# A change to a kernel

A Trainium2 kernel in raw Bass. Each change is traced through the code before it is run; then its result is given, and at the end why.

## The inputs

From the reference program:

~~~python
kernel_name = 'mk_adj_resnorm_d4_adj_r2_9172c1'
~~~

The reference program's inputs, by name, type and shape:

~~~text
x: float32 [4096, 128]
adj: float32 [4096, 4096]
L0_gnn_kernel: float32 [128, 128]
L0_gnn_bias: float32 [128]
L0_gnn_beta: float32 [4096]
L1_gnn_W1: float32 [128, 20]
L1_gnn_b1: float32 [20]
L1_gnn_W2: float32 [20, 20]
L1_gnn_b2: float32 [20]
L1_gnn_W3: float32 [20, 128]
L1_gnn_b3: float32 [128]
L2_gnn_W: float32 [128, 128]
L2_gnn_b: float32 [128]
L3_gnn_W_l: float32 [128, 128]
L3_gnn_W_r: float32 [128, 128]
L3_gnn_W_h: float32 [128, 128]
L3_gnn_W_g: float32 [128, 128]
L3_gnn_gamma: float32 [1]
~~~

## The kernel

This version passes the check below. Parts that the changes do not touch are left out, as marked.

~~~python
from contextlib import ExitStack
import numpy as np
from collections import namedtuple
import concourse.bass as bass
from concourse import mybir
F32 = mybir.dt.float32
F32R = mybir.dt.float32r
ALU = mybir.AluOpType
ACT = mybir.ActivationFunctionType
AX_X = mybir.AxisListType.X
P = 128
N = 4096
D = 128
H = 20
NB = N // P
CB = 4
CW = CB * P
NC = NB // CB
GB = 2
NG = NB // GB
TW = GB * CW
NSWEEP = 6
NARROW = (1, 2, 3)
FLAT = (0, 1, 2, 3)
S4, S5 = 4, 5
NSUM = NG - 1
RAW = 8
HL = 4
XP = 4
EPS = 1e-5
SQRT_GUARD = 1e-8
GQ = N // CW
KP = NB // 2
PW = 2 * CW
NT = GQ * KP
SUB_AT = 18
EXP_AT = 19
LAG = 21
RING = 22
SPLIT = tuple(range(1, KP, 2))
NSPLIT = len(SPLIT)
STAGES = {
    "xb": (0, 3, 4, 5), "bx": (0,), "xw": (0, 3, 4), "at": range(6), "sq": (0,),
    "h1": (1, 2), "dinv0": (0,), "deg": (0,), "inv": (0,), "dg2": (0,), "t1": (0, 3, 4),
    "resid": (0, 3, 4), "b3": (3,), "lb": (3,), "bst": (0, 3, 4), "agg": (0, 3, 4), "var": (0, 3, 4), "std": (0, 3, 4),
    "rc": (0, 3, 4), "rstd": (0, 3, 4), "norm": (0, 3, 4), "xt": (0, 3), "ht": (5,), "uw": (0, 1, 2),
    "vw": (3,), "xfin": (5,), "mm1": range(6), "rr": (0,), "mm2": (1, 2), "tx": (0, 3), "mu": (0, 3),
}
def done(stage, s, r):
    return r + (1 + NC * sum(q < s for q in STAGES[stage]))
ORDER = (tuple(range(NC)), tuple(reversed(range(NC))), tuple(range(NC)), tuple(reversed(range(NC))))
AHEAD = (1, 2, 2)
LATE = 1
KEPT = tuple((c, c + 1) if c + 1 < NC else (c, c - 1) for c in range(NC))
Item = namedtuple("Item", "d h kept fused seq")
def row(s, r):
    return ORDER[s][r] if s in FLAT else r
def joined(s, c, d):
    return s < len(AHEAD) and used(s, c, d) and ORDER[s].index(c) - ORDER[s].index(d) >= AHEAD[s]
def used(s, c, d):
    return s == 0 or not joined(s - 1, c, d)
def held(s, c, d):
    return d in KEPT[c] and not (s == 0 and c == LATE)
def order_of(s, c):
    mine = [d for d in range(NC) if used(s, c, d)]
    if s == 0:
        last = [d for d in mine if c > 0 and d in KEPT[c] and d != c - 1] + [d for d in mine if d == c - 1]
    else:
        last = [d for d in (c + 1, c - 1, c) if d in mine and d in KEPT[c]]
        if s == 1:
            mine.reverse()
    return [d for d in mine if d not in last] + last
def plan():
    items, seq = {}, 0
    for s in FLAT:
        for r, c in enumerate(ORDER[s]):
            here = []
            for d in order_of(s, c):
                for h in range(CB // GB):
                    streamed = not held(s, c, d)
                    here.append(Item(d, h, not streamed, joined(s, c, d), seq if streamed else None))
                    seq += streamed
            items[s, r] = here
    return items, seq
ITEMS, T_WIDE = plan()
STORES = [(s, r) for s in FLAT for r in range(NC) if any(i.fused for i in ITEMS[s, r])]
def stored(s, c):
    return STORES.index((s, ORDER[s].index(c))) + 1 if (s, ORDER[s].index(c)) in STORES else 0
def same_bank(s, r):
    return max((n + 1 for n, (q, t) in enumerate(STORES) if (q, t) < (s, r) and t % 2 == r % 2), default=0)
def build(nc, adj_s, x_dram, beta_in, ident_in, comb_in, w, out):
    with ExitStack() as ctx:
        def sb(name, shape, dt=F32, on=ctx):
            return on.enter_context(nc.sbuf_tensor(name, shape, dt))
        def bank(name):
            return ctx.enter_context(nc.psum_tensor(name, [P, CW], F32))
        ident = sb("ident", [P, P])
        comb = sb("comb", [P, P])
        ones_f = sb("ones_f", [P, P])
        k0 = sb("k0", [P, D])
        w1 = sb("w1", [P, H])
        w2 = sb("w2", [H, H])
        w3 = sb("w3", [P, D])
        w_l2 = sb("w_l2", [P, D])
        w_q, w_k, w_h, w_g = (sb(n, [P, D]) for n in ("w_q", "w_k", "w_h", "w_g"))
        bias0 = sb("bias0", [P, D])
        bias3, bias_l2 = sb("bias3", [P, D]), sb("bias_l2", [P, D])
        b1, b2 = sb("b1", [H, 1]), sb("b2", [H, 1])
        gamma = sb("gamma", [P, 1])
        beta = sb("beta", [P, NB])
        dinv = sb("dinv", [P, NB])
        sq, deg, inv, dg2 = (sb(n, [P, CB]) for n in ("sq", "deg", "inv", "dg2"))
        stats = sb("stats", [P, CB, 6])
        mv = sb("mv", [P, CB, 2])
        ve, std, rstd, nmr = (sb(n, [P, CB]) for n in ("ve", "std", "rstd", "nmr"))
        mv_all = sb("mv_all", [P, NB * 2])
        w_mean = sb("w_mean", [P, 1])
        ones_d = sb("ones_d", [P, 1])
        x = sb("x", [P, NB * D])
        with ExitStack() as narrow:
            kept_v = sb("kept_v", [P, 4, TW], F32, narrow)
        v = sb("v", [P, NB * D])
        with ExitStack() as narrow:
            h_a = sb("h_a", [P, NB * H], F32, narrow)
        o_s = sb("o_s", [P, CW])
        o_s_rest = sb("o_s_rest", [P, NB * H - CW])
        with ExitStack() as narrow:
            kept_x = sb("kept_x", [P, 4, TW], F32, narrow)
        xf = sb("xf", [P, NB * D])
        with ExitStack() as swp:
            with ExitStack() as narrow:
                kept_s = sb("kept_s", [P, 4, TW], F32, narrow)
            st_hi = sb("st_hi", [P, NB * D], F32R, swp)
            with ExitStack() as narrow:
                kept_l = sb("kept_l", [P, 4, TW], F32, narrow)
            st_lo = sb("st_lo", [P, NB * D], F32R, swp)
            raw = sb("raw", [P, RAW, TW], F32, swp)
            with ExitStack() as narrow:
                kept_t = sb("kept_t", [P, 8, TW], F32, narrow)
            t_hi = sb("t_hi", [P, HL, TW], F32R, swp)
            t_lo = sb("t_lo", [P, HL, TW], F32R, swp)
            kept_e = sb("kept_e", [P, 4, TW], F32, swp)
            with ExitStack() as early:
                x0 = sb("x0", [P, NB * D], F32, early)
            kept_late = sb("kept_late", [P, 4, TW], F32, swp)
            sums = sb("sums", [P, NC, CW], F32, swp)
            at = sb("at", [P, CW], F32, swp)
            xb = sb("xb", [P, CW], F32, swp)
            xt = sb("xt", [P, CW], F32, swp)
            xs = sb("xs", [P, CW], F32, swp)
            xn = sb("xn", [P, CW], F32, swp)
            bx = sb("bx", [P, CW], F32, swp)
            rsum = sb("rsum", [P, TW], F32, swp)
        with ExitStack() as att:
            k_hi = sb("k_hi", [P, N - CW], F32R, att)
            k_lo = sb("k_lo", [P, N - CW], F32R, att)
            p_hi = sb("p_hi", [P, 2, PW], F32R, att)
            v_hi = sb("v_hi", [P, NSPLIT, 2 * D], F32R, att)
            v_lo = sb("v_lo", [P, NSPLIT, 2 * D], F32R, att)
            peak = sb("peak", [P, PW], F32, att)
            folded_peak = sb("folded_peak", [P, CW], F32, att)
            with ExitStack() as plain:
                ring = sb("ring", [P, RING, PW], F32, plain)
            ring_lo = sb("ring_lo", [P, RING, PW], F32R, att)
            bt = sb("bt", [P, CW], F32, att)
            q_hi = sb("q_hi", [P, 2, CW], F32R, att)
            q_lo = sb("q_lo", [P, 2, CW], F32R, att)
            k0_hi = sb("k0_hi", [P, CW], F32R, att)
            k0_lo = sb("k0_lo", [P, CW], F32R, att)
            m4, lrec, lg = (sb(n, [P, CB], F32, att) for n in ("m4", "lrec", "lg"))
            stats_a = sb("stats_a", [P, CB, 6], F32, att)
            mv_a = sb("mv_a", [P, CB, 2], F32, att)
            ve_a, std_a, rstd_a, nmr_a = (sb(n, [P, NB], F32, att) for n in ("ve_a", "std_a", "rstd_a", "nmr_a"))
        h_b = rsum[:, 0:NB * H]
        w_t = bx
        w_qk, w_hg = k0, w_l2
        acc01 = ctx.enter_context(nc.psum_tensor("acc01", [P, PW], F32))
        acc = [acc01[:, 0:CW], acc01[:, CW:PW]]
        rs01 = ctx.enter_context(nc.psum_tensor("rs01", [P, PW], F32))
        e0, e1 = bank("e0"), bank("e1")
        e23 = ctx.enter_context(nc.psum_tensor("e23", [P, PW], F32))
        e2, e3 = e23[:, 0:CW], e23[:, CW:PW]
        ahead = [rs01[:, 0:CW], rs01[:, CW:PW]]
        free_banks = (e0, e1)
        def sem(name):
            return ctx.enter_context(nc.semaphore(name))
        past_wait = sem("past_wait")
        const_in, memset_done, out_done = sem("const_in"), sem("memset_done"), sem("out_done")
        x_in = [sem(f"x_in{i}") for i in range(XP)]
        raw_in = [sem(f"raw_in{i}") for i in range(RAW)]
        res_in, x_all = sem("res_in"), sem("x_all")
        row0_in = [sem(f"row0_in{i}") for i in range(4)]
        sums_done = sem("sums_done")
        hi_done, lo_done, pe_tile, pe_acc, sum_done = sem("hi_done"), sem("lo_done"), sem("pe_tile"), sem("pe_acc"), sem("sum_done")
        st_hi_done, st_lo_done = sem("st_hi_done"), sem("st_lo_done")
        late_in = sem("late_in")
        S = {k: sem(f"s_{k}") for k in STAGES}
        (wt_mm, wt_done, wt_mean, wt_scaled, wt_centred, qk_mm, qk_done, q_mm, q_hi_done,
         q_lo_done, k_hi_done, k_lo_done, v1_done, vh_done, vl_done, s_mm, s_copied, s_maxed,
         folded, mt_mm, m4_done, diag_done, row_mm, subbed, exped, ph_done, pl_done, pv_mm,
         bt_done, out_mm, lrec_done, lg_done, o1_done, o2_done, sa_done, ga_done, mva_done, fin_ve,
         fin_std, fin_rc, fin_nmr, fin_x, fin_xa, fin_xp, l_mm) = (sem(n) for n in (
            "wt_mm wt_done wt_mean wt_scaled wt_centred qk_mm qk_done q_mm q_hi_done "
            "q_lo_done k_hi_done k_lo_done v1_done vh_done vl_done s_mm s_copied s_maxed "
            "folded mt_mm m4_done diag_done row_mm subbed exped ph_done pl_done pv_mm "
            "bt_done out_mm lrec_done lg_done o1_done o2_done sa_done ga_done mva_done fin_ve "
            "fin_std fin_rc fin_nmr fin_x fin_xa fin_xp l_mm").split())
        def cols(t, c, width=CW):
            return t[:, c * width:(c + 1) * width] if isinstance(c, int) else t[:, bass.ds(c * width, width)]
        def blocks(ap, n=CB):
            return ap.rearrange("p (b f) -> p b f", b=n)
        def spread(ap, n=CB, width=D):
            return ap.unsqueeze(2).broadcast_to([P, n, width])
        def over_blocks(ap, n=CB):
            return ap.unsqueeze(1).broadcast_to([P, n, D])
        def chunks(eng, step):
            for s in range(NSWEEP):
                if s in FLAT:
                    for c in range(NC):
                        step(s, c, c % 2)
                    continue
                step(s, 0, 0)
                step(s, 1, 1)
                with eng.Fori(0, (NC - 2) // 2) as i:
                    step(s, i * 2 + 2, 0)
                    step(s, i * 2 + 3, 1)
        def first(c):
            return isinstance(c, int) and c == 0
        def before(s, c):
            return (s - 1, NC - 1) if first(c) else (s, c - 1)
        def wide_no(s, c, g):
            return c * NG + ((s - S4) * NC * NG + g)
        def tile_no(s, c, g):
            return T_WIDE + wide_no(s, c, g)
        def group_no(s, c, g):
            return NG - 1 - g if s == S4 and first(c) else g
        def slot_no(s, c, g):
            return (T_WIDE + g) % RAW
        def landed(s, c, g):
            return c * (16 * NG // RAW) + 16 * ((T_WIDE + (s - S4) * NC * NG + g) // RAW + 1)
        def wait_slot(sp, s, c, g):
            if s == S4 and first(c) and g < RAW:
                sp.wait_ge(pe_tile, T_WIDE - RAW + g + 1)
            else:
                sp.wait_ge(lo_done, wide_no(s, c, g) - (RAW - 1))
        def wait_ring(sp, seq):
            t = seq - RAW
            if t < 0:
                return
            for r in range(NC):
                for n, i in enumerate(ITEMS[0, r]):
                    if i.seq == t:
                        sp.wait_ge(sum_done, r * NSUM + max(n, 1))
            sp.wait_ge(pe_tile, t + 1)
        def kept_tile(c, d, h):
            n = 2 * KEPT[c].index(d) + h
            region, base = {7: (kept_v, 0), 6: (kept_s, 0), 5: (kept_l, 0), 4: (kept_t, 0), 3: (kept_t, 4),
                            2: (kept_e, 0), 1: (kept_late, 0), 0: (kept_x, 0)}[c]
            return region[:, base + n, :]
        def tile_of(s, r, i):
            return kept_tile(row(s, r), i.d, i.h) if i.kept else raw[:, i.seq % RAW, :]
        def wait_tile(eng, s, r, i):
            c = row(s, r)
            if not i.kept:
                eng.wait_ge(raw_in[i.seq % RAW], 16 * (i.seq // RAW + 1))
            elif s == 0 and c == 0:
                eng.wait_ge(row0_in[2 * i.d + i.h], 16)
            elif s == 0:
                eng.wait_ge(res_in, 64 * (c - 1))
            elif s == 1 and c == LATE:
                eng.wait_ge(late_in, 64)
        def group(t, g):
            return t[:, g * GB * D:(g + 1) * GB * D]
        def block_of(t, b):
            return t[:, b * D:(b + 1) * D]
        def ticks(tick, keys_of=None):
            for t in range(NT + LAG):
                if keys_of and t % 2 == 0 and t // 2 + 1 < NC:
                    keys_of(t // 2 + 1)
                tick(t)
        def slot(n):
            return ring[:, n % RING, :]
        def key_block(b):
            if b < CB:
                return block_of(k0_hi, b), block_of(k0_lo, b)
            return block_of(k_hi, b - CB), block_of(k_lo, b - CB)
        def split_no(n):
            return n // KP * NSPLIT + SPLIT.index(n % KP)
        def split_pair(m):
            return m // NSPLIT * KP + SPLIT[m % NSPLIT]
        def ends(t):
            i, r = divmod(t - (KP - 1) - LAG, KP)
            return i if 0 <= i < GQ else None, r
        TURNED = {r: [q for q in range(NC) if (q + 1 if q > 3 else q + 2) == r] for r in range(NC)}
        S4_PREPARED = {0: 2, 1: 1, 13: 0}
        LN_PARTS = ((0, 16), (16, 24), (24, NB))
        LN_SCALES = (NT - 34, NT - 4)
        POOL_LN = {NT - 53: (0, 3), NT - 51: (3, 6), NT - 49: (6, 9), NT - 47: (9, 12), NT - 45: (12, 14), NT - 43: (14, 16),
                   NT - 15: (16, 18), NT - 13: (18, 20), NT - 11: (20, 22), NT - 9: (22, 24)}
        LN_LAST = (NB - 2 * CB, NB - 3, NB)
        RESULT = ((0, 9, "fin_xp", 1), (9, 16, "fin_xp", 2), (16, 24, "fin_xp", 3), LN_LAST[:2] + ("fin_x", 1),
                  LN_LAST[1:] + ("fin_xa", 1))
        def score_bank(t):
            return (rs01, e23, acc01)[t % 3] if t < KP - 1 else (e23, rs01)[t % 2]
        def same_bank_earlier(t):
            if t < 3:
                return None
            return t - 3 if t <= KP else t - 2
        def query_bank(i):
            return free_banks[(i - 1) % 2]
        consts = [(ident, ident_in), (comb, comb_in), (k0, w["L0_gnn_kernel"]), (w1, w["L1_gnn_W1"]),
# ... lines 312 to 318 left out
                  (gamma, w["L3_gnn_gamma"].partition_broadcast(P)), (beta, beta_in)]
        n_const = 16 * len(consts)
        def h_of(s):
            return h_b if s == 2 else h_a
        def alone(eng):
            eng.sem_inc(past_wait, 1)
        def wait_h(eng, s, d):
            eng.wait_ge(S["uw"], done("uw", s, ORDER[s].index(d)))
        def wait_source(eng, s, d):
            if s == S4:
                eng.wait_ge(S["vw"], done("vw", 3, ORDER[3].index(d)))
            else:
                eng.wait_ge(S["xw"], done("xw", 4, d))
        def stationary_no(s, d):
            return ORDER[3].index(d) + 1 if s == S4 else NC + d + 1
        block = ctx.enter_context(nc.Block())
        @block.sync
        def _(sp):
            def tile(c, g):
                return rows(adj_s, c * NG + g)
            def rows(t, n):
                return t[n] if isinstance(n, int) else t[bass.ds(n, 1)].rearrange("a p n -> (a p) n")
            def load_kept(c):
                if c > 2:
                    sp.wait_ge(res_in, 64 * (c - 2))
                for d in KEPT[c]:
                    for h in range(2):
                        sp.dma_start(kept_tile(c, d, h), tile(c, 2 * d + h)).then_inc(res_in, 16)
            def load_late():
                sp.wait_ge(pe_acc, NC)
                for d in KEPT[LATE]:
                    for h in range(2):
                        sp.dma_start(kept_tile(LATE, d, h), tile(LATE, 2 * d + h)).then_inc(late_in, 16)
# ... lines 352 to 370 left out
            def step(s, c, par):
                if s in FLAT:
                    flat(s, c)
                    return
                for g in range(NG):
                    wait_slot(sp, s, c, g)
                    k = slot_no(s, c, g)
                    sp.dma_start(raw[:, k, :], tile(c, group_no(s, c, g))).then_inc(raw_in[k], 16)
            chunks(sp, step)
            for a, b, by, count in RESULT:
                sp.wait_ge({"fin_x": fin_x, "fin_xa": fin_xa, "fin_xp": fin_xp}[by], count)
                sp.dma_start(out[:, a * D:b * D], v[:, a * D:b * D]).then_inc(out_done, 16)
            sp.wait_ge(out_done, 16 * len(RESULT))
        @block.gpsimd
        def _(pool):
# ... lines 386 to 422 left out
            def keys_lo(c):
                pool.wait_ge(k_hi_done, c + 1)
                nc.gpsimd.tensor_tensor(cols(k_lo, c - 1), cols(v, c), cols(k_hi, c - 1).bitcast(F32),
                                        ALU.subtract).then_inc(k_lo_done, 1)
            def add_one(j):
                part = cols(x, j, 2 * CW)
                nc.gpsimd.tensor_tensor(blocks(part, NC), blocks(part, NC),
                                        ones_f[:, :].unsqueeze(1).broadcast_to([P, NC, D]),
                                        ALU.add).then_inc(v1_done, 1)
            def normalise_first(a, b):
                pool.wait_ge(fin_nmr, 1 if b <= LN_PARTS[0][1] else 2)
                for n in range(a, b):
                    i = nc.gpsimd.tensor_scalar(block_of(v, n), block_of(xf, n), rstd_a[:, n:n + 1],
                                                nmr_a[:, n:n + 1], ALU.mult, ALU.add)
                if b in [r[1] for r in RESULT]:
                    i.then_inc(fin_xp, 1)
            def weights_lo(n):
                m = split_no(n)
                pool.wait_ge(ph_done, m + 1)
                nc.gpsimd.tensor_tensor(ring_lo[:, n % RING, :], slot(n), p_hi[:, m % 2, :].bitcast(F32),
                                        ALU.subtract).then_inc(pl_done, 1)
# ... lines 444 to 455 left out
        def _(act):
            def stationary_hi(s, d):
                if s == S5:
                    act.wait_ge(pe_tile, tile_no(S4, NC - 1, 2 * d + 1) + 1)
                wait_source(act, s, d)
                nc.scalar.activation(cols(st_hi, d), cols(v if s == S4 else x, d), ACT.Copy).then_inc(st_hi_done, 1)
            def evacuate(s, c, par):
                if s in NARROW:
                    return
                if s == 0:
                    act.wait_ge(pe_acc, c + 1)
                else:
                    act.wait_ge(pe_tile, tile_no(s, c, NG - 1) + 1)
                if not (s == 0 and first(c)):
                    act.wait_ge(S["mm1"], done("mm1", s, c) - 1)
                nc.scalar.activation(at[:, :], acc[par][:, :], ACT.Copy).then_inc(S["at"], 1)
            def store_ahead(s, r):
                if (s, r) not in STORES:
                    return
                act.wait_ge(pe_acc, s * NC + r + 1)
                if s > 0:
                    act.wait_ge(S["at"], done("at", s, r))
                nc.scalar.activation(sums[:, row(s, r), :], ahead[r % 2], ACT.Copy).then_inc(sums_done, 1)
            def second(s, c):
                if s == 0:
                    act.wait_ge(S["mm1"], done("mm1", s, c))
                    nc.scalar.activation(sq[:, :], e1[:, 0:CB], ACT.Sqrt).then_inc(S["sq"], 1)
                elif s in (1, 2):
                    act.wait_ge(S["mm1"], done("mm1", s, c))
                    nc.scalar.activation(xt[0:H, :], e2[0:H, :], ACT.Relu,
                                         bias=(b1 if s == 1 else b2)[:, 0:1]).then_inc(S["h1"], 1)
                elif s == 5:
                    act.wait_ge(S["mm1"], done("mm1", s, c))
                    nc.scalar.activation(cols(v, c), e2[:, :], ACT.Copy).then_inc(S["ht"], 1)
            def deviation(s, c):
                if s in STAGES["std"]:
                    act.wait_ge(S["var"], done("var", s, c))
                    nc.scalar.activation(std[:, :], ve[:, :], ACT.Sqrt).then_inc(S["std"], 1)
            def normalise(s, c):
                if s in STAGES["norm"]:
                    act.wait_ge(S["rstd"], done("rstd", s, c))
                    if not (s == 0 and first(c)):
                        act.wait_ge(S["xw"], done("xw", s, c) - 1)
                    for b in range(CB):
                        i = nc.scalar.activation(block_of(xn, b), block_of(xs, b), ACT.Identity,
                                                 bias=nmr[:, b:b + 1], scale=rstd[:, b:b + 1])
                    i.then_inc(S["norm"], 1)
            def transposed(s, c):
                if s in STAGES["xt"]:
                    act.wait_ge(S["tx"], done("tx", s, c))
                    if not (s == 0 and first(c)):
                        act.wait_ge(S["mu"], done("mu", s, c) - 1)
                    nc.scalar.activation(xt[:, :], e2[:, :], ACT.Copy).then_inc(S["xt"], 1)
            def next_h(s, c):
                if s in STAGES["uw"]:
                    if s == 0:
                        act.wait_ge(S["mu"], done("mu", s, c))
                    else:
                        act.wait_ge(S["mm2"], done("mm2", s, c))
                    nc.scalar.activation(cols(h_of(s + 1), row(s, c), CB * H), e3[:, 0:CB * H],
                                         ACT.Copy).then_inc(S["uw"], 1)
# ... lines 517 to 574 left out
            def query_hi(i):
                act.wait_ge(q_mm, i + 1)
                nc.scalar.activation(q_hi[:, i % 2, :], query_bank(i)[:, :], ACT.Copy).then_inc(q_hi_done, 1)
# ... lines 578 to 586 left out
            def keys_hi(c):
                if c == NC - 1:
                    act.wait_ge(S["ht"], done("ht", 5, c))
                nc.scalar.activation(cols(k_hi, c - 1), cols(v, c), ACT.Copy).then_inc(k_hi_done, 1)
            def values_hi(j):
                k = SPLIT[j]
                act.wait_ge(v1_done, 2 * k * D // (2 * CW) + 1)
                nc.scalar.activation(v_hi[:, j, :], x[:, 2 * k * D:2 * (k + 1) * D], ACT.Copy).then_inc(vh_done, 1)
            def exponent(n):
                act.wait_ge(subbed, n + 1)
                nc.scalar.activation(slot(n), slot(n), ACT.Exp).then_inc(exped, 1)
                if n % KP in SPLIT:
                    m = split_no(n)
                    act.wait_ge(exped, n + 1)
                    if m > 1:
                        act.wait_ge(pv_mm, split_pair(m - 2) + 1)
                    nc.scalar.activation(p_hi[:, m % 2, :], slot(n), ACT.Copy).then_inc(ph_done, 1)
            def copy_scores(t):
                act.wait_ge(s_mm, t + 1)
                if t >= RING:
                    act.wait_ge(pv_mm, t - RING + 1)
                nc.scalar.activation(slot(t), score_bank(t)[:, :], ACT.Copy).then_inc(s_copied, 1)
            def evacuate_weighted(i):
                act.wait_ge(pv_mm, (i + 1) * KP)
                if i > 0:
                    act.wait_ge(out_mm, i)
                nc.scalar.activation(bt[:, :], acc[i % 2][:, :], ACT.Copy).then_inc(bt_done, 1)
            def last_deviation(part):
                a, b = LN_PARTS[part]
                act.wait_ge(fin_ve, part + 1)
                nc.scalar.activation(std_a[:, a:b], ve_a[:, a:b], ACT.Sqrt).then_inc(fin_std, 1)
            def last_norm(a, b):
                act.wait_ge(fin_nmr, 3)
                for n in range(a, b):
                    i = nc.scalar.activation(block_of(v, n), block_of(xf, n), ACT.Identity,
                                             bias=nmr_a[:, n:n + 1], scale=rstd_a[:, n:n + 1])
                i.then_inc(fin_xa, 1)
            def tick(t):
# ... lines 625 to 637 left out
                if t in LN_SCALES:
                    last_deviation(LN_SCALES.index(t))
            ticks(tick, keys_hi)
            evacuate_weighted(GQ - 1)
# ... lines 642 to 644 left out
        def _(dve):
# ... lines 646 to 661 left out
            def fold(c):
                dve.wait_ge(sum_done, c * NSUM + NSUM)
                nc.vector.tensor_tensor(rsum[:, 0:CW], rsum[:, 0:CW], rsum[:, CW:2 * CW],
                                        ALU.add).then_inc(S["rr"], 1)
            def stationary_lo(s, d):
                dve.wait_ge(st_hi_done, stationary_no(s, d))
                nc.vector.tensor_tensor(cols(st_lo, d), cols(v if s == S4 else x, d), cols(st_hi, d).bitcast(F32),
                                        ALU.subtract).then_inc(st_lo_done, 1)
            def evacuate_narrow(s, r):
                if s not in NARROW:
                    return
                c = row(s, r)
                dve.wait_ge(pe_acc, s * NC + r + 1)
                dve.wait_ge(S["mm1"], done("mm1", s, r) - 1)
                if stored(s - 1, c):
                    dve.wait_ge(sums_done, stored(s - 1, c))
                    nc.vector.tensor_tensor(at[:, :], acc[r % 2], sums[:, c, :], ALU.add).then_inc(S["at"], 1)
                else:
                    nc.vector.tensor_copy(at[:, :], acc[r % 2]).then_inc(S["at"], 1)
            def degrees(s, c):
                if first(c):
                    dve.wait_ge(const_in, n_const)
                dve.wait_ge(S["sq"], done("sq", s, c))
                nc.vector.tensor_tensor(deg[:, :], e1[:, 0:CB], cols(beta, c, CB), ALU.add).then_inc(S["deg"], 1)
                nc.vector.tensor_scalar(dg2[:, :], sq[:, :], SQRT_GUARD, None, ALU.add).then_inc(S["dg2"], 1)
                dve.wait_ge(S["deg"], done("deg", s, c))
                nc.vector.reciprocal(inv[:, :], deg[:, :]).then_inc(S["inv"], 1)
                dve.wait_ge(S["dg2"], done("dg2", s, c))
                nc.vector.reciprocal(cols(dinv, c, CB), dg2[:, :]).then_inc(S["dinv0"], 1)
# ... lines 691 to 736 left out
            def scales(s, c):
                if s in STAGES["rc"]:
                    dve.wait_ge(S["std"], done("std", s, c))
                    nc.vector.reciprocal(rstd[:, :], std[:, :]).then_inc(S["rc"], 1)
                    dve.wait_ge(S["rc"], done("rc", s, c))
                    nc.vector.scalar_tensor_tensor(out=nmr[:, :], in0=mv[:, :, 0], scalar=-1.0, in1=rstd[:, :],
                                                   op0=ALU.mult, op1=ALU.mult).then_inc(S["rstd"], 1)
            def laplacian_h(r):
                dve.wait_ge(S["mu"], done("mu", 3, r))
                c = row(3, r)
                here = blocks(cols(v, c))
                nc.vector.tensor_tensor(here, blocks(e3[:, :]), over_blocks(bias_l2[:, :]), ALU.add).then_inc(S["lb"], 1)
                dve.wait_ge(S["lb"], done("lb", 3, r))
                nc.vector.tensor_tensor(here, here, spread(cols(dinv, c, CB)), ALU.mult).then_inc(S["vw"], 1)
# ... lines 751 to 817 left out
            def centre_weights():
                dve.wait_ge(wt_done, 1)
                nc.vector.reduce_sum(w_mean[:, :], w_t[:, 2 * D:3 * D], AX_X).then_inc(wt_mean, 1)
                dve.wait_ge(wt_mean, 1)
                nc.vector.tensor_scalar(w_mean[:, :], w_mean[:, :], 1.0 / D, None, ALU.mult).then_inc(wt_scaled, 1)
                dve.wait_ge(wt_scaled, 1)
                nc.vector.tensor_tensor(w_t[:, 2 * D:3 * D], w_t[:, 2 * D:3 * D],
                                        w_mean[:, 0:1].broadcast_to([P, D]), ALU.subtract).then_inc(wt_centred, 1)
            def query_lo(i):
                dve.wait_ge(q_hi_done, i + 1)
                nc.vector.tensor_tensor(q_lo[:, i % 2, :], query_bank(i)[:, :], q_hi[:, i % 2, :].bitcast(F32),
                                        ALU.subtract).then_inc(q_lo_done, 1)
            chunks(dve, step)
            def values_lo(j):
                k = SPLIT[j]
                dve.wait_ge(vh_done, j + 1)
                nc.vector.tensor_tensor(v_lo[:, j, :], x[:, 2 * k * D:2 * (k + 1) * D],
                                        v_hi[:, j, :].bitcast(F32), ALU.subtract).then_inc(vl_done, 1)
# ... lines 836 to 850 left out
            def diagonal(i):
                dve.wait_ge(mt_mm, i + 1)
                if i > 0:
                    dve.wait_ge(row_mm, i)
                nc.vector.reduce_max(m4[:, :], blocks(free_banks[i % 2][:, :]), AX_X).then_inc(m4_done, 1)
            def subtract(n):
                i, k = divmod(n, KP)
                if k == 0:
                    dve.wait_ge(row_mm, i + 1)
                row = free_banks[i % 2][:, :].unsqueeze(1).broadcast_to([P, 2, CW])
                part = blocks(slot(n), 2)
                nc.vector.tensor_tensor(part, part, row, ALU.subtract).then_inc(subbed, 1)
            def finish_sums(i):
                dve.wait_ge(l_mm, i + 1)
                nc.vector.reciprocal(lrec[:, :], acc[i % 2][:, 0:CB]).then_inc(lrec_done, 1)
                dve.wait_ge(lrec_done, i + 1)
                nc.vector.tensor_scalar(lg[:, :], lrec[:, :], gamma[:, 0:1], None, ALU.mult).then_inc(lg_done, 1)
            def finish_add(i):
                dve.wait_ge(lg_done, i + 1)
                dve.wait_ge(out_mm, i + 1)
                nc.vector.tensor_tensor(blocks(o_s[:, :]), blocks(free_banks[i % 2][:, :]), spread(lg[:, :]),
                                        ALU.mult).then_inc(o1_done, 1)
                dve.wait_ge(o1_done, i + 1)
                nc.vector.tensor_tensor(cols(xf, i), o_s[:, :], cols(xf, i), ALU.add).then_inc(o2_done, 1)
            def finish_stats(i):
                dve.wait_ge(o2_done, i + 1)
                for b in range(CB):
                    n = nc.vector.bn_stats(stats_a[:, b, :], block_of(xf, i * CB + b))
                n.then_inc(sa_done, 1)
                dve.wait_ge(sa_done, i + 1)
                for b in range(CB):
                    n = nc.vector.bn_aggr(mv_a[:, b, :], stats_a[:, b, :])
                n.then_inc(ga_done, 1)
                dve.wait_ge(ga_done, i + 1)
                nc.vector.tensor_copy(cols(mv_all, i, 2 * CB), mv_a[:, :, :].rearrange("p b t -> p (b t)")).then_inc(
                    mva_done, 1)
            mva = mv_all[:, :].rearrange("p (b t) -> p b t", t=2)
            def last_variance(part):
                a, b = LN_PARTS[part]
                dve.wait_ge(mva_done, b // CB)
                nc.vector.tensor_scalar(ve_a[:, a:b], mva[:, a:b, 1], EPS, None, ALU.add).then_inc(fin_ve, 1)
            def last_scales(part):
                a, b = LN_PARTS[part]
                dve.wait_ge(fin_std, part + 1)
                nc.vector.reciprocal(rstd_a[:, a:b], std_a[:, a:b]).then_inc(fin_rc, 1)
                dve.wait_ge(fin_rc, part + 1)
                nc.vector.scalar_tensor_tensor(out=nmr_a[:, a:b], in0=mva[:, a:b, 0], scalar=-1.0,
                                               in1=rstd_a[:, a:b], op0=ALU.mult, op1=ALU.mult).then_inc(fin_nmr, 1)
                dve.wait_ge(fin_nmr, part + 1)
            def last_norm(a, b):
                for n in range(a, b):
                    i = nc.vector.tensor_scalar(block_of(v, n), block_of(xf, n), rstd_a[:, n:n + 1],
                                                nmr_a[:, n:n + 1], ALU.mult, ALU.add)
                i.then_inc(fin_x, 1)
            def tick(t):
# ... lines 906 to 925 left out
                if t + 1 in LN_SCALES:
                    last_variance(LN_SCALES.index(t + 1))
                if t - 1 in LN_SCALES:
                    last_scales(LN_SCALES.index(t - 1))
            ticks(tick)
            finish_sums(GQ - 1)
# ... lines 932 to 937 left out
        def _(pe):
# ... lines 939 to 971 left out
            def epilogue_2(s, c):
                if s in (1, 2):
                    pe.wait_ge(S["h1"], done("h1", s, c))
                    pe.wait_ge(S["uw"], done("uw", s, c) - 1)
                    for b in range(CB):
                        i = mm(e3[:, b * H:(b + 1) * H], xt[0:H, b * P:(b + 1) * P],
                               w2[:, :] if s == 1 else ident[0:H, 0:H], start=True, stop=True)
                    i.then_inc(S["mm2"], 1)
            def epilogue_3(s, c):
                if s in (0, 3):
                    pe.wait_ge(S["norm"], done("norm", s, c))
                    for b in range(CB):
                        i = mm(e2[:, b * D:(b + 1) * D], block_of(xn, b), ident[:, :], is_transpose=True,
                               start=True, stop=True)
                    i.then_inc(S["tx"], 1)
# ... lines 987 to 1000 left out
            def turn_weights():
                for n, t in enumerate((w_q, w_k, w_h)):
                    i = mm(block_of(e1, n), t[:, :], ident[:, :], is_transpose=True, start=True, stop=True)
                i.then_inc(wt_mm, 1)
            def fold_weights():
                pe.wait_ge(wt_centred, 1)
                mm(block_of(e1, 0), block_of(w_t, 0), block_of(w_t, 1), start=True, stop=True)
                mm(block_of(e1, 1), block_of(w_t, 2), w_g[:, :], start=True, stop=True).then_inc(qk_mm, 1)
            def query(i):
                if i == 0:
                    pe.wait_ge(qk_done, 1)
                    pe.wait_ge(S["ht"], done("ht", 5, 0))
                if i == 1:
                    pe.wait_ge(S["xfin"], done("xfin", 5, NC - 1))
                if i > 2:
                    pe.wait_ge(o1_done, i - 2)
                mm(query_bank(i)[:, :], w_qk[:, :], cols(v, i), start=True, stop=True).then_inc(q_mm, 1)
# ... lines 1018 to 1058 left out
            def narrow_sweep(s, r):
# ... lines 1060 to 1063 left out
                def hooks(n):
                    last = n == len(items) - 1
                    if s == 1 and r == 0:
                        if n < 0:
# ... lines 1068 to 1071 left out
                    if n == (1 if r > 0 else -1):
                        epilogue_1(ps, pr, pr % 2)
                    if ps < 3 and (n == (min(4, len(items) - 1) if r > 0 else -1)):
                        epilogue_2(ps, pr)
                    if s == 3:
# ... lines 1077 to 1083 left out
                for n, i in enumerate(items):
# ... lines 1085 to 1096 left out
                    if i.fused:
                        for j in range(GB):
                            b, k = i.d * CB + i.h * GB + j, 32 * (2 * (1 - i.h) + j)
                            m = mm(f[k:k + H, :], h_next[:, b * H:(b + 1) * H], t[:, j * CW:(j + 1) * CW],
                                   start=(i.d == joint[0]), stop=(i.d == joint[-1]))
                    if n == len(items) - 1:
                        m.then_inc(pe_acc, 1)
                    elif not i.kept:
                        m.then_inc(pe_tile, 1)
                    hooks(n)
            def step(s, c, par):
                if s == 0:
                    first_sweep(c, par)
                elif s in FLAT:
                    narrow_sweep(s, c)
                else:
                    wide_sweep(s, c, par)
# ... lines 1114 to 1169 left out
            def transpose_peak(i):
                pe.wait_ge(folded, i + 1)
                for b in range(CB):
                    n = mm(block_of(free_banks[i % 2], b), block_of(folded_peak, b), ident[:, :],
                           is_transpose=True, start=True, stop=True)
                n.then_inc(mt_mm, 1)
            def peak_row(i):
                pe.wait_ge(m4_done, i + 1)
                for b in range(CB):
                    n = mm(block_of(free_banks[i % 2], b), m4[:, b:b + 1].broadcast_to([P, P]), ident[:, :],
                           is_transpose=True, start=True, stop=True)
                n.then_inc(row_mm, 1)
            def weighted(n):
# ... lines 1183 to 1189 left out
                if k in SPLIT:
                    j, m = SPLIT.index(k), split_no(n)
                    if i == 0:
                        pe.wait_ge(vl_done, j + 1)
# ... lines 1194 to 1208 left out
            def out_proj(i):
                pe.wait_ge(bt_done, i + 1)
                for b in range(CB):
                    n = mm(acc[i % 2][:, b:b + 1], block_of(bt, b), ones_d[:, 0:1], start=True, stop=True)
                n.then_inc(l_mm, 1)
                for b in range(CB):
                    n = mm(block_of(free_banks[i % 2], b), block_of(bt, b), w_hg[:, :], start=True, stop=True)
                n.then_inc(out_mm, 1)
# ... lines 1217 to 1234 left out
INPUTS = ["beta", "L0_gnn_kernel", "L0_gnn_bias", "L1_gnn_W1", "L1_gnn_b1", "L1_gnn_W2", "L1_gnn_b2", "L1_gnn_b3",
          "L2_gnn_W", "L2_gnn_b", "L3_gnn_W_l", "L3_gnn_W_r", "L3_gnn_W_h", "L3_gnn_W_g",
          "L3_gnn_gamma"]
def kernel(**inputs):
# ... lines 1239 to 1255 left out
    aps = {k: nc.dram_tensor(f"in_{k}", a.shape, F32, kind="ExternalInput").ap() for k, a in arrays.items()}
    out = nc.dram_tensor("out", (P, NB * D), F32, kind="ExternalOutput").ap()
# ... lines 1258 to 1261 left out
~~~

## The check

Each version is built for the chip and then run in the instruction-level simulator with its race detector on. The run must end, and the outputs must be finite and agree with the reference within bounds. A version can fail by a data race, a semaphore race, a deadlock, NaN or inf, wrong values, a read of memory that it has not written, or a refusal by the build. The simulator fills memory that was never written with NaN and refuses most reads of bytes that still belong to an earlier tile. The race detector takes semaphore waits and drains, with what follows from them, as order. Queue order serves between TensorE's matmuls and transposes, except in the row-tile case below; on another engine it does not order a compute instruction's write after an earlier compute instruction's read, whatever the distance. It also counts as data races, when nothing orders them, two engines on one PSUM bank and 32-partition quadrant, reads included; two matmuls from different row tiles of one tiling mode into one bank and quadrant; and two Pool instructions in which different Q7 cores both read or both write the same 16 partitions, the cores being counted from each operand's start partition. A wait on an engine's compute instruction covers its earlier compute instructions. Most reads of SBUF or PSUM bytes last written under another tensor's name are refused, padding included.

## Change 1, to the kernel above

~~~diff
--- before.py
+++ after.py
@@ -49,7 +49,7 @@
 def done(stage, s, r):
     return r + (1 + NC * sum(q < s for q in STAGES[stage]))
 ORDER = (tuple(range(NC)), tuple(reversed(range(NC))), tuple(range(NC)), tuple(reversed(range(NC))))
-AHEAD = (1, 2, 2)
+AHEAD = (1, 2, 1)
 LATE = 1
 KEPT = tuple((c, c + 1) if c + 1 < NC else (c, c - 1) for c in range(NC))
 Item = namedtuple("Item", "d h kept fused seq")
~~~

### Trace

1. The single hunk sets `AHEAD[2]` from 2 to 1. It alters `joined(2, c, d)`, hence `used(3, c, d)`, the plan `ITEMS`, `T_WIDE`, `STORES` with `sums_done` counts, the raw slots for later tiles, and which sweep-2 tiles also multiply `h_next` into an `ahead` bank.

2. The sets, by hand, with NC = 8. Sweep 0: `joined` is c-d >= 1, so sweep 1 uses d >= c. Sweep 1 runs reversed, so its index difference is d-c, and it joins d >= c+2. Sweep 2 therefore uses d <= c+1, both before and after. Sweep 2 used to join d <= c-2; it now joins d <= c-1. Sweep 3 used d >= c-1 and now uses d >= c. Each (c, d) pair is still covered exactly once for sweep 3, so no sum loses a term.

3. Does the streaming count stay coherent? Sweep 3 drops d = c-1 for c = 1..7, 14 items, of which row 7's two with d = 6 are kept. So 12 streamed tiles go and `T_WIDE` falls by 12. `slot_no`, `landed` and `tile_no` all derive from `T_WIDE`, and `i.seq` comes from the same plan. Every row's last item is still d = c, h = 1, which is kept (`LATE` affects only s == 0), so `pe_acc` replaces no streamed tile's `pe_tile`. These counts close.

4. Do the stores line up? `STORES` gains (2, 1), since row 1 now has fused items. `store_ahead` tests the same list, and `stored(2, c)` gives its count. Before rewriting `sums[:, 1, :]`, ACT waits for `S["at"]` at `done("at", 2, 1)`, which follows the vector read of the old sum. That wait closes the overwrite.

5. When does a fused tile have its operand? In sweep 2, `h_next` for block d comes from `next_h(2, d)`, which writes `h_of(3)` = `h_a` and increments `S["uw"]`. That activation waits `S["mm2"]` at `done("mm2", s, c)`. The only increment is in the PE's `epilogue_2`, whose call in `hooks` is `if ps < 3 and (n == (min(4, len(items) - 1) if r > 0 else -1))`, and `hooks(n)` stands after item n's matmuls. So in row r > 0 the previous row's `h_next` cannot exist until the PE has issued item 4, or the last item.

6. Item order in sweep 2: for c < 7, `KEPT[c]` = (c, c+1), so `last` = [c+1, c] and the list is 0..c-1, c+1, c. Row 1 gives d = 0, 0, 2, 2, 1, 1, six items. Items n = 0 and 1 are d = 0, fused now (1-0 >= 1). Their `h_next` needs `uw` of (2, 0), which needs `epilogue_2(2, 0)` after n = 4 of this same row. Row 2 has d = 1 at n = 2, 3, and row 3 has d = 2 at n = 4, 5, the first again ahead of the hook. Row 4 has d = 3 at n = 6, 7, after the hook. Row 7 has d = 6 at n = 12, 13, also after it.

7. Did the old plan avoid this? Row 2 fused d = 0 at n = 0, whose `epilogue_2` was issued in row 1 after n = 4; ACT could finish independently of row 2. The new row 1 has no such earlier call.

8. Is there a wait on `uw` before the fused matmul? Those lines in `narrow_sweep` are partly left out. `wait_h(eng, s, d)` waits `done("uw", s, ORDER[s].index(d))`, keyed on block and sweep. In the passing code, row 2 item 0 reads `h_next` block 0, while the printed `epilogue_2` waits in row 1 reach only `done("uw", 2, 0) - 1`. The cross-engine read therefore needs another wait, most plausibly this helper with the current sweep and `i.d`. With it, row 1 makes the PE wait for `done("uw", 2, 0)` at n = 0; ACT waits `mm2`; `mm2` lies behind on the PE's own stream. The cycle is closed on every schedule.

9. If the hidden wait were tied to a fixed distance of two rows instead, the PE would read `h_a` before its write. That is the lesser possibility.

10. Remaining place: sweep 3's rows 0 to 6 are shorter, row 1 (c = 6) having 4 items instead of 6. The `s == 3` hooks are left out, so no claim rests on them.

11. Weighing: counts, slots and stores follow the plan. The early fused item in sweep 2, row 1, demands a result whose producing matmul is later in the same PE stream. The forecast is a deadlock there, with a race as the alternative if the unseen wait is not per block.

Verdict before the run: it deadlocks (chance of passing: 3 in 100).

### Result

The version deadlocked.

~~~text
DeadlockException: Deadlock detected!
simulate(): machine quiescent with 8 timeline(s) still parked — deadlock:
  Core 0: PE waits for ACT, ACT waits for PE.
  The program has branches, so an instruction said to be still to come may never run.
  Core 0: PE is stuck at I-7393 (EventSemaphore, just before kernel.py:1095): s_uw (Sem154) is 16 and must be >= 17. ACT I-2093 (Activation, kernel.py:515) would add 1, but comes 1 instruction after I-2091, where ACT is stuck; 7 more instructions would add to it.
  Core 0: ACT is stuck at I-2091 (Activation, kernel.py:485): s_mm1 (Sem157) is 16 and must be >= 17. PE I-7404 (Matmult, kernel.py:950) would add 1, but comes 9 instructions after I-7393, where PE is stuck; 23 more instructions would add to it.
  Core 0: DVE is stuck at I-4520 (EventSemaphore, just before kernel.py:678): pe_acc (Sem126) is 17 and must be >= 18. PE I-7420 (Matmult, kernel.py:1095) would add 1, but comes 22 instructions after I-7393, where PE is stuck; 14 more instructions would add to it.
  Core 0: SP is stuck at I-487 (DMACopy, kernel.py:369): pe_tile (Sem125) is 142 and must be >= 143. PE I-7397 (Matmult, kernel.py:1100) would add 1, but comes 4 instructions after I-7393, where PE is stuck; 223 more instructions would add to it.
  Core 0: PL is stuck at I-1516 (EventSemaphore, just before kernel.py:420): s_norm (Sem151) is 8 and must be >= 9. ACT I-2150 (Activation, kernel.py:500) would add 1, but comes 35 instructions after I-2091, where ACT is stuck; 11 more instructions
~~~

## Trying a fix

Steps 5, 6 and 8 found it: s_uw 17 is `done("uw", 2, 0)`, which the PE awaits in sweep 2, row 1, and s_mm1 17, where ACT waits, comes from `epilogue_1(2, 0)`, still behind. Both epilogues must precede item 0, as in row 0.

~~~diff
--- before.py
+++ after.py
@@ -1070,7 +1070,7 @@
                             epilogue_4(ps, pr)
                         return
-                    if n == (1 if r > 0 else -1):
+                    if n == (1 if r > 0 and s != 2 else -1):
                         epilogue_1(ps, pr, pr % 2)
-                    if ps < 3 and (n == (min(4, len(items) - 1) if r > 0 else -1)):
+                    if ps < 3 and (n == (min(4, len(items) - 1) if r > 0 and s != 2 else -1)):
                         epilogue_2(ps, pr)
                     if s == 3:
~~~

Before each row of sweep 2 the PE now issues both epilogues of the previous row, whose inputs need only finished rows, so every block c-1 exists before its fused items. The counts stay as they were. The patch rests on `hooks(-1)` likely being called in every row. The larger risk is sweep 3: its first rows now have 2 and 4 items, and the left-out hooks there may name an item that no longer exists. Chance of passing: 69 in 100.

The patched version deadlocked.

~~~text
DeadlockException: Deadlock detected!
simulate(): machine quiescent with 25 timeline(s) still parked — deadlock:
  Core 0: ACT waits for DVE, DVE waits for PE, PE waits for ACT.
  The program has branches, so an instruction said to be still to come may never run.
  Core 0: ACT is stuck at I-2205 (Activation, kernel.py:493): s_var (Sem147) is 13 and must be >= 14. DVE I-4739 (TensorScalarPtr, kernel.py:736) would add 1, but comes 19 instructions after I-4710, where DVE is stuck; 6 more instructions would add to it.
  Core 0: DVE is stuck at I-4710 (TensorTensor, kernel.py:748): s_mu (Sem
~~~

### A second try, on top of the first

The first fault is gone; another, which it hid, now shows in sweep 3. ACT waits in `deviation(3, 5)` for s_var 14, which is `done("var", 3, 5)`. DVE, 19 instructions before that result, waits in `laplacian_h`, likely for row 4. The message is cut before the s_mu count and the PE's line. `TURNED` puts q = 3 and 4 into row 5. With `AHEAD[2]` at 1, row 5 (c = 2) has items d = 2..7, 12 instead of 14. A left-out hook for q = 4 likely names item 12 or 13, so mu(3, 4) is never issued, and the PE likely waits in row 6 for norm(3, 5). The pair has to sit in a row of 14 items; row 6 now has them. Moving q = 4 there shifts the old schedule by one row, as the lengths shifted.

~~~diff
--- before.py
+++ after.py
@@ -292,5 +292,5 @@
             i, r = divmod(t - (KP - 1) - LAG, KP)
             return i if 0 <= i < GQ else None, r
-        TURNED = {r: [q for q in range(NC) if (q + 1 if q > 3 else q + 2) == r] for r in range(NC)}
+        TURNED = {r: [q for q in range(NC) if (q + 1 if q > 4 else q + 2) == r] for r in range(NC)}
         S4_PREPARED = {0: 2, 1: 1, 13: 0}
         LN_PARTS = ((0, 16), (16, 24), (24, NB))
~~~

Row 5 keeps only q = 3 in its 12 items, as row 4 formerly held q = 2 in 12, and row 6 takes q = 4 and 5 in 14, as row 5 formerly took 3 and 4. Row 7 is unchanged, and q stays ascending, so the counts hold. The risk is left-out code on ACT, DVE or the PE that ties row 4 or 5 to the old schedule, or a later hook on item numbers. Chance of passing: 66 in 100.

The patched version passed the check.

The passing run confirms the order in sweep 2 and shows that placing q = 4 in row 6 cleared the second stop. That a left-out hook was lost in row 5 stays a guess, and so does "The pair has to sit in a row of 14 items": the run shows only that this placement passes. The first patch was run alone and met the second deadlock; the `TURNED` edit was not run without it, and nothing was run on a chip. The patch cures the fault, with `AHEAD[2]` still 1. "Both epilogues must precede item 0" holds in row 1 only; row 2 needs them before item 2, row 3 before item 4, and rows 4 to 7 were safe already. The second try moves only q = 4; q = 0 to 3 stay in rows that are now two items shorter, so it does not shift the whole schedule. Why it works rests on left-out lines.

## Why change 1 failed

A row may fuse a block only at an item that stands after both epilogue calls for that block on the PE's own stream, since ACT builds `h_next` from what they produce. The rule comes from the in-order PE stream and the two conditions in `hooks`. Before the change, `AHEAD[2]` = 2 protected these lines: the block came from two rows back, and its epilogues had been issued a row earlier.

The runs showed a second fault, in sweep 3. The change also takes d = c-1 out of its rows, so rows 0 to 6 have two items fewer than before. Most likely a hook placed by item number, in the row that `TURNED` assigns it, no longer fitted inside a shorter row. With the pair of turned rows in row 6, which has as many items as row 5 used to have, the check passes. Whether a hook was lost, and which, rests on left-out lines and on a message that is cut off.

A chip would hang too: the Trainium skill's page on debugging hangs lists an unsatisfiable set of semaphore waits as a cause (not run).

The trace in hindsight. The forecast was right. Steps 5 and 6 decided it, setting the hook position against row 1's items; the orders given for rows 1, 2, 3, 4 and 7 recount correctly.

Step 8's "ACT waits `mm2`" names a wait that `next_h` does contain, but not the place where ACT stopped: ACT stopped sooner, in `second`, because `epilogue_1` after item 1 is also behind the blocked item. The trace never used that nearer hook.

Step 3's "Every row's last item is still d = c, h = 1" fails for sweep 0, where rows c > 0 end with d = c-1 and row 0 ends with d = 7; the change does not touch that.

Step 8 guessed a left-out wait; the message confirms its value. That settles the doubt in step 9: the wait is present, so the PE blocks and does not race.

Step 10 noticed the shorter rows of sweep 3 and rested no claim on them. The second deadlock arose in that sweep, and the patched version passed only once `TURNED` was moved too.

To carry over. When a change lets a row consume the result of a nearer earlier row, find the item index at which it is first needed and compare it with the index after which the same engine issues every epilogue stage producing it, in the short rows first. Where the change also shortens rows, recheck each hook placed by item number.
